# A change to a kernel

A Trainium2 kernel in Tile for eight cores. Each change is traced through the code before it is run; then its result is given, and at the end why.

## The inputs

From the reference program:

~~~python
kernel_name = 'mk_recurrent_d2_jaxref_r8_05c400'
~~~

The reference program's inputs, by name, type and shape, before any split over the cores:

~~~text
L0_attn_X: bfloat16 [4, 1024, 128]
L0_attn_W_qkv: bfloat16 [128, 3072]
L0_attn_W_out: bfloat16 [1024, 128]
L0_ffn_router_w: bfloat16 [8, 128]
L0_ffn_w_fc: bfloat16 [8, 512, 128]
L0_ffn_w_proj: bfloat16 [8, 128, 512]
L0_ffn_shared_fc: bfloat16 [512, 128]
L0_ffn_shared_proj: bfloat16 [128, 512]
L1_attn_dt: bfloat16 [64]
L1_attn_A: bfloat16 [64]
L1_attn_Bmat: bfloat16 [128, 64]
L1_attn_C: bfloat16 [64, 128]
L1_attn_D: bfloat16 [128]
L1_attn_norm_w: bfloat16 [128]
L1_ffn_w_gate: bfloat16 [352, 128]
L1_ffn_w_up: bfloat16 [352, 128]
L1_ffn_w_down: bfloat16 [128, 352]
~~~

## The kernel

This version passes the check below.

~~~python
import numpy as np
import concourse.bass as bass
from concourse import mybir
from concourse.masks import make_identity
F32 = mybir.dt.float32
F16 = mybir.dt.float16
BF = mybir.dt.bfloat16
U32 = mybir.dt.uint32
AL = mybir.AluOpType
AF = mybir.ActivationFunctionType
AX = mybir.AxisListType
H = 16
def input_shard_spec():
    chip = ("core_a", "core_b", "hbm")
    return {
        "L0_attn_X": (("core_a", "core_b"), None, None),
        "L0_ffn_w_fc": (chip, None, None),
        "L0_ffn_w_proj": (chip, None, None),
    }
def kernel(tc, ins, outs):
    nc = tc.nc
    out = outs[0]
    V, A, P, T, S = nc.vector, nc.scalar, nc.gpsimd, nc.tensor, nc.sync
    msk = np.zeros((8, 64, 1), np.float32)
    msk[1::2] = 1.0
    msk_d = nc.inline_tensor(msk)
    row0 = np.zeros((128, 2), np.float32)
    row0[1:, 0] = 1.0
    row0[0, 1] = 1.0
    row0_d = nc.inline_tensor(row0)
    from contextlib import ExitStack
    es = ExitStack()
    with es:
        cst = es.enter_context(tc.sbuf_pool(name="cst", bufs=1))
        wk = es.enter_context(tc.sbuf_pool(name="wk", bufs=2))
        qk = es.enter_context(tc.sbuf_pool(name="qk", bufs=3))
        ps = es.enter_context(tc.psum_pool(name="ps", bufs=1))
        wm = ExitStack()
        w2 = wm.enter_context(tc.sbuf_pool(name="w2", bufs=2))
        BANK = dict(mp=0, sc=0, tp=2, av=3, big=4, sp=4, up=4, y0=4, tt=5, gu0=6, ss=3, ua=0, ub=1)
        def big():
            return ps.tile([128, 2, 512], F32, name="big", bufs=2, offset=8192)
        def bank(tag, shape, dt, bufs=1):
            return ps.tile(shape, dt, name=tag, bufs=bufs, offset=BANK[tag] * 2048)
        X = ins["L0_attn_X"]
        x_all = cst.tile([128, 8, 128], BF, name="x_all")
        S.dma_start(out=x_all[:].rearrange("p (g i) d -> p g (i d)", i=2), in_=X[0, :, :].rearrange("(g p i) d -> p g (i d)", p=128, i=2))
        wfc = w2.tile([128, 2, 4, 128], BF, name="wfc", bufs=1)
        wpj = w2.tile([128, 2, 512], BF, name="wpj", bufs=1)
        S.dma_start(out=wfc[:, 0], in_=ins["L0_ffn_w_fc"][0, :, :].rearrange("(p c) d -> p c d", c=4))
        S.dma_start(out=wpj[:, 0, :], in_=ins["L0_ffn_w_proj"][0, :, :])
        wqkv = w2.tile([128, 3072], BF, name="wqkv", bufs=1)
        S.dma_start(out=wqkv[:], in_=ins["L0_attn_W_qkv"][:, :])
        r01 = cst.tile([128, 2], F32, name="r01")
        S.dma_start(out=r01[:], in_=row0_d[:, :])
        rw = cst.tile([8, 128], BF, name="rw")
        S.dma_start(out=rw[:], in_=ins["L0_ffn_router_w"][:, :])
        S.dma_start(out=wfc[:, 1], in_=ins["L0_ffn_shared_fc"][:, :].rearrange("(p c) d -> p c d", c=4))
        S.dma_start(out=wpj[:, 1, :], in_=ins["L0_ffn_shared_proj"][:, :])
        wg = cst.tile([128, 2, 3, 128], BF, name="wg")
        wd = cst.tile([128, 352], BF, name="wd")
        wout = cst.tile([128, 8, 128], BF, name="wout")
        sdt = cst.tile([64, 2], BF, name="sdt")
        dtb = cst.tile([128, 64], BF, name="dtb")
        bm = cst.tile([128, 64], BF, name="bm")
        cm = cst.tile([65, 128], BF, name="cm")
        nw = cst.tile([128, 1], BF, name="nw")
        mk = cst.tile([64, 1], F32, name="mk")
        def late_loads():
            for i, n in enumerate(("L1_ffn_w_gate", "L1_ffn_w_up")):
                S.dma_start(out=wg[:, i, 0:2, :], in_=ins[n][0:256, :].rearrange("(c p) d -> p c d", p=128))
                S.dma_start(out=wg[0:96, i, 2, :], in_=ins[n][256:352, :])
            S.dma_start(out=wd[:], in_=ins["L1_ffn_w_down"][:, :])
            S.dma_start(out=wout[:], in_=ins["L0_attn_W_out"][:, :].rearrange("(c p) d -> p c d", p=128))
            S.dma_start(out=sdt[:, 0:1], in_=ins["L1_attn_dt"][:].rearrange("(s o) -> s o", o=1))
            S.dma_start(out=sdt[:, 1:2], in_=ins["L1_attn_A"][:].rearrange("(s o) -> s o", o=1))
            S.dma_start(out=dtb[:], in_=ins["L1_attn_dt"][:].rearrange("(o s) -> o s", o=1).broadcast_to([128, 64]))
            S.dma_start(out=bm[:], in_=ins["L1_attn_Bmat"][:, :])
            S.dma_start(out=cm[0:64, :], in_=ins["L1_attn_C"][:, :])
            S.dma_start(out=cm[64:65, :], in_=ins["L1_attn_D"][:].rearrange("(o d) -> o d", o=1))
            S.dma_start(out=nw[:], in_=ins["L1_attn_norm_w"][:].rearrange("(d o) -> d o", o=1))
            S.dma_start(out=x_own[:], in_=X[0, :, :].rearrange("(t h p) d -> h p t d", h=2, p=128)[bass.ds(half, 1)].rearrange("h p t d -> (h p) t d"))
            S.dma_start(out=mk[:], in_=msk_d[bass.ds(pid, 1), :, :].rearrange("o p k -> (o p) k"))
        pid = nc.partition_id()
        half = pid % 2
        batch = pid // 2
        wz = cst.tile([128, 512], BF, name="wz")
        V.memset(wz[:], 0.0)
        wup = bank("av", [128, 512], F32)
        for i in range(8):
            T.matmul(wup[:], wz[:, 0:128], wz[:], start=True, stop=True)
        eps = cst.tile([128, 2], F32, name="eps")
        V.memset(eps[:, 0:1], 1e-5)
        V.memset(eps[:, 1:2], 1e-11)
        km = cst.tile([128, 1], F32, name="km")
        V.memset(km[:], -1.5 * 2.0**22)
        wu = cst.tile([128, 4], F32, name="wu")
        V.memset(wu[:], 1.0)
        A.activation(wu[:, 1:2], wu[:, 0:1], AF.Sqrt)
        idb = cst.tile([128, 128], BF, name="idb")
        make_identity(nc, idb[:])
        idh = cst.tile([128, 128], F16, name="idh")
        P.tensor_copy(idh[:], idb[:])
        mh = cst.tile([128, 8], F32, name="mh")
        P.memset(mh[:], -0.5)
        def rsqrt(dst, src, eps, n):
            if eps is not None:
                P.tensor_scalar(dst, src, eps, None, AL.add)
                src = dst
            P.tensor_tensor(dst, src, mh[:, 0:n], AL.pow)
        KM = 1.5 * 2.0**22
        def quant(dst, src, nb, tag, wk=wk, floor=1e-12, EA=V, EM=None, ES=V, act=False):
            n = nb * 16
            sv = src.rearrange("p (b k) -> p b k", k=16)
            am = wk.tile([128, nb], F32, name="q_am" + tag)
            V.tensor_reduce(am[:], sv, axis=AX.X, op=AL.max, apply_absolute_value=True)
            sc = wk.tile([128, nb], F32, name="q_sc" + tag)
            V.tensor_scalar(sc[:], am[:], 1.0 / 6.0, floor, AL.mult, AL.max)
            iv = wk.tile([128, nb], F32, name="q_iv" + tag)
            V.reciprocal(iv[:], sc[:])
            a = wk.tile([128, n], F32, name="q_a" + tag)
            av = a[:].rearrange("p (b k) -> p b k", k=16)
            EA.tensor_tensor(av, sv, iv[:].unsqueeze(2).broadcast_to([128, nb, 16]), AL.mult)
            e = wk.tile([128, n], U32, name="q_e" + tag)
            V.tensor_scalar(e[:], a[:].bitcast(U32), 0x7F800000, None, AL.bitwise_and)
            m = wk.tile([128, n], F32, name="q_m" + tag)
            if act:
                A.activation(m[:], e[:].bitcast(F32), AF.Relu, scale=KM, bias=km[:, 0:1])
            else:
                V.tensor_scalar(m[:], e[:].bitcast(F32), 1.0, KM, AL.max, AL.mult)
            t = wk.tile([128, n], F32, name="q_t" + tag)
            if act:
                V.scalar_tensor_tensor(t[:], m[:], KM, a[:], AL.add, AL.add)
                V.scalar_tensor_tensor(t[:], t[:], KM, m[:], AL.subtract, AL.subtract)
            else:
                ES.tensor_tensor(t[:], a[:], m[:], AL.add)
                ES.tensor_tensor(t[:], t[:], m[:], AL.subtract)
            return (EM or EA).tensor_tensor(dst.rearrange("p (b k) -> p b k", k=16), t[:].rearrange("p (b k) -> p b k", k=16), sc[:].unsqueeze(2).broadcast_to([128, nb, 16]), AL.mult)
        def quant2(dst, src, nb, wk):
            n = nb * 16
            tag = "s%d" % nb
            sv = src.rearrange("p (b k) -> p b k", k=16)
            tl = {}
            def one():
                for k in "m", "c", "i":
                    tl[k] = wk.tile([128, nb], F32, name="q_" + k + tag)
                V.tensor_reduce(tl["m"][:], sv, axis=AX.X, op=AL.max, apply_absolute_value=True)
                V.tensor_scalar(tl["c"][:], tl["m"][:], 1.0 / 6.0, 1e-12, AL.mult, AL.max)
                V.reciprocal(tl["i"][:], tl["c"][:])
                tl["a"] = wk.tile([128, n], F32, name="q_a" + tag)
                P.tensor_tensor(tl["a"][:].rearrange("p (b k) -> p b k", k=16), sv, tl["i"][:].unsqueeze(2).broadcast_to([128, nb, 16]), AL.mult)
            def two():
                a = tl["a"]
                e = wk.tile([128, n], U32, name="q_e" + tag)
                V.tensor_scalar(e[:], a[:].bitcast(U32), 0x7F800000, None, AL.bitwise_and)
                m = wk.tile([128, n], F32, name="q_mm" + tag)
                V.tensor_scalar(m[:], e[:].bitcast(F32), 1.0, KM, AL.max, AL.mult)
                P.tensor_tensor(a[:], a[:], m[:], AL.add)
                P.tensor_tensor(a[:], a[:], m[:], AL.subtract)
                P.tensor_tensor(dst.rearrange("p (b k) -> p b k", k=16), a[:].rearrange("p (b k) -> p b k", k=16), tl["c"][:].unsqueeze(2).broadcast_to([128, nb, 16]), AL.mult)
            return one, two
        xn = w2.tile([128, 8, 128], F16, name="xn", bufs=1)
        xnT = cst.tile([128, 8, 128], F16, name="xnT")
        kT = cst.tile([128, 1024], F16, name="kT")
        Vx = cst.tile([128, 8, 16, 65], F16, name="Vx")
        GT = cst.tile([128, 16, 128], F16, name="GT")
        attn = cst.tile([128, 4, 1024], F16, name="attn")
        attnT = cst.tile([128, 4, 8, 128], F16, name="attnT")
        g0 = cst.tile([128, 4, 128], F32, name="g0")
        rT = cst.tile([128, 8], BF, name="rT")
        wgT = cst.tile([128, 2, 352], F16, name="wgT")
        wdT = cst.tile([128, 3, 128], BF, name="wdT")
        V.memset(Vx[:, :, :, 64], 1.0)
        wall = w2.tile([128, 8, 8, 128], BF, name="wall", bufs=1)
        wmine = w2.tile([128, 8, 128], BF, name="wmine", bufs=1)
        wsh = w2.tile([128, 8, 128], BF, name="wsh", bufs=1)
        def turn(k, w):
            tw = big()[:].rearrange("p a b -> p (a b)").bitcast(BF).rearrange("p (c d) -> p c d", d=128)
            for c in range(4):
                T.transpose(tw[:, c, :], wfc[:, k, c, :], idb[:])
            for c in range(4):
                T.transpose(tw[:, 4 + c, :], wpj[:, k, :].rearrange("p (f c) -> p c f", c=4)[:, c, :], idb[:])
            A.copy(w[:, 0:4, :], tw[:, 0:4, :])
            return A.copy(w[:, 4:8, :], tw[:, 4:8, :])
        wv3 = wqkv[:].rearrange("p (h d j) -> p j h d", d=64, j=3)
        gmine = w2.tile([128, 2, 128], F16, name="gmine", bufs=1)
        def g_own():
            wo = w2.tile([128, 2, 128], BF, name="wo", bufs=1)
            P.tensor_copy(wo[:], wqkv[:, bass.ds(pid * 384, 384)].rearrange("p (x j) -> p j x", j=3)[:, 0:2, :])
            tq = bank("tp", [128, 2, 128], BF)
            for j in range(2):
                T.transpose(tq[:, j, :], wo[:, j, :], idb[:])
            wT2 = w2.tile([128, 2, 128], BF, name="wT2", bufs=1)
            A.mul(wT2[:, 0, :], tq[:, 0, :], 0.125)
            A.copy(wT2[:, 1, :], tq[:, 1, :])
            gq = big()
            for z in range(2):
                T.matmul(gq[:, z, 0:128], wT2[z * 64:z * 64 + 64, 0, :], wT2[z * 64:z * 64 + 64, 1, :], start=True, stop=True)
            g00 = wk.tile([128, 2], F32, name="g00")
            V.tensor_copy(g00[:], gq[:, :, 0])
            V.tensor_tensor(gmine[:], gq[:, :, 0:128], g00[:].unsqueeze(2).broadcast_to([128, 2, 128]), AL.subtract)
        turned = turn(0, wmine)
        for hf in range(2):
            mv = wk.tile([128, 4, 2], F32, name="mv%d" % hf)
            st = wk.tile([128, 4, 6], F32, name="st%d" % hf)
            for t in range(4):
                V.bn_stats(st[:, t, :], x_all[:, hf * 4 + t, :])
            for t in range(4):
                V.bn_aggr(mv[:, t, :], st[:, t, :])
            sd = wk.tile([128, 4], F32, name="sd%d" % hf)
            A.activation(sd[:], mv[:, :, 1], AF.Sqrt, bias=eps[:, 0:1])
            rs = wk.tile([128, 4], F32, name="rs%d" % hf)
            V.reciprocal(rs[:], sd[:])
            nm_ = wk.tile([128, 4], F32, name="nm%d" % hf)
            V.scalar_tensor_tensor(nm_[:], mv[:, :, 0], -1.0, rs[:], AL.mult, AL.mult)
            for t in range(4):
                k = hf * 4 + t
                if t < 3:
                    V.tensor_scalar(xn[:, k, :], x_all[:, k, :], mv[:, t, 0:1], rs[:, t:t + 1], AL.subtract, AL.mult)
                else:
                    A.activation(xn[:, k, :], x_all[:, k, :], AF.Identity, scale=rs[:, t:t + 1], bias=nm_[:, t:t + 1])
            tp = bank("mp", [128, 4, 128], F16, 2)
            for t in range(4):
                T.transpose(tp[:, t, :], xn[:, hf * 4 + t, :], idh[:])
            V.tensor_copy(xnT[:, hf * 4:hf * 4 + 4, :], tp[:])
        with tc.issue_after(turned.ins):
            A.activation(wu[:, 2:3], xn[:, 7, 0:1], AF.Exp, scale=0.0)
        xqT = cst.tile([128, 4, 128], F16, name="xqT")
        V.tensor_copy(xqT[:].rearrange("p t (k i) -> p t i k", i=2), xnT[:, :, bass.ds(half * 64, 64)].rearrange("p (t i) k -> p t i k", i=2))
        x_own = cst.tile([128, 4, 128], BF, name="x_own")
        qrhs = xqT[:].rearrange("p t k -> p (t k)")
        tr = bank("tp", [128, 8], BF)
        T.transpose(tr[:], rw[:], idb[0:8, 0:8])
        V.tensor_copy(rT[:], tr[:])
        lg = bank("tp", [128, 4, 8], F32)
        for t in range(4):
            T.matmul(lg[:, t, :], xqT[:, t, :], rT[:], start=True, stop=True)
        l = wk.tile([128, 4, 8], F32, name="l")
        V.tensor_copy(l[:], lg[:])
        lm = wk.tile([128, 4, 8], F32, name="lm")
        for t in range(4):
            V.max(lm[:, t, :], l[:, t, :])
        ld = wk.tile([128, 4, 8], F32, name="ld")
        V.tensor_tensor(ld[:], l[:], lm[:, :, 0:1].broadcast_to([128, 4, 8]), AL.subtract)
        sel = wk.tile([128, 4, 8], F32, name="sel")
        V.tensor_tensor(sel[:], l[:], lm[:, :, 1:2].broadcast_to([128, 4, 8]), AL.is_ge)
        ex = wk.tile([128, 4, 8], F32, name="ex")
        A.activation(ex[:], ld[:], AF.Exp)
        eh = wk.tile([128, 4, 8], F32, name="eh")
        A.activation(eh[:], ld[:], AF.Exp, scale=0.5)
        rr = wk.tile([128, 4, 8], F32, name="rr")
        V.tensor_tensor(rr[:], eh[:], sel[:], AL.mult)
        zs = wk.tile([128, 4], F32, name="zs")
        V.tensor_reduce(zs[:], ex[:], axis=AX.X, op=AL.add)
        V.tensor_tensor(ex[:], ex[:], sel[:], AL.mult)
        z2 = wk.tile([128, 4], F32, name="z2")
        V.tensor_reduce(z2[:], ex[:], axis=AX.X, op=AL.add)
        zf = wk.tile([128, 4], F32, name="zf")
        V.tensor_scalar(zf[:], zs[:], 1e-9, None, AL.mult)
        V.tensor_tensor(z2[:], z2[:], zf[:], AL.max)
        rden = wk.tile([128, 4], F32, name="rden")
        rsqrt(rden[:], z2[:], None, 4)
        rw_ = wk.tile([128, 8, 4], F16, name="rw_")
        V.tensor_tensor(rw_[:].rearrange("p e t -> p t e"), rr[:], rden[:].unsqueeze(2).broadcast_to([128, 4, 8]), AL.mult)
        V.tensor_scalar(kT[:], xnT[:].rearrange("p t k -> p (t k)"), r01[:, 0:1], r01[:, 1:2], AL.mult, AL.add)
        g_own()
        with tc.collective(replica_groups=[list(range(8))], shared_outs=[wall[:], GT[:]], sems=2) as cc:
            i0 = cc.remote_dma_broadcast_einops(wall[:].rearrange("p r c d -> p r (c d)"), wmine[:].rearrange("p c d -> p (c d)"), remote_sem=cc.sems[0], repeat="R p f -> S p R f")
            i1 = cc.remote_dma_broadcast_einops(GT[:].rearrange("p (r z) i -> p r (z i)", z=2), gmine[:].rearrange("p z i -> p (z i)"), remote_sem=cc.sems[1], repeat="R p f -> S p R f")
            cc.wait_inc(cc.sems[0], i0, acquire=[wall[:]])
            cc.wait_inc(cc.sems[1], i1, acquire=[GT[:]])
        turn(1, wsh)
        R = w2.tile([128, 8, 512], F16, name="R", bufs=1)
        rwT = w2.tile([32, 128], F16, name="rwT", bufs=1)
        def rows():
            tr2 = bank("tp", [32, 128], F16)
            T.transpose(tr2[:], rw_[:].rearrange("p e t -> p (e t)"), idh[:])
            V.tensor_copy(rwT[:], tr2[:])
            rd = nc.dram_tensor("rw_rows", (8, 512), F16, kind="Internal")
            S.dma_start(out=rd[:, :].rearrange("e (t p) -> (e t) p", p=128), in_=rwT[:])
            for e0 in range(2, 8, 2):
                last_R = S.dma_start(out=R[:, e0:e0 + 2, :].rearrange("p e k -> p (e k)"), in_=rd[e0:e0 + 2, :].rearrange("(o e) k -> o (e k)", o=1).broadcast_to([128, 1024]))
            with tc.issue_after(last_R.ins):
                late_loads()
        def vproj(t):
            if t % 2 == 0:
                vp = big()
                for n in range(2):
                    T.matmul(vp[:, n, :], xnT[:, t, :], wv3[:, 2, n * 8:(n + 1) * 8, :], start=True, stop=True)
                A.copy(Vx[:, t, :, 0:64], vp[:].rearrange("p n (h d) -> p (n h) d", d=64))
                return
            for n in range(2):
                vp = bank("mp", [128, 512], F32, 2)
                T.matmul(vp[:], xnT[:, t, :], wv3[:, 2, n * 8:(n + 1) * 8, :], start=True, stop=True)
                V.tensor_copy(Vx[:, t, n * 8:(n + 1) * 8, 0:64], vp[:].rearrange("p (h d) -> p h d", d=64))
        qs, nms, avs, pTs = {}, {}, {}, {}
        last_mm = [None]
        HP = H // 2
        def prep_q(s):
            t, hp = divmod(s, HP)
            qp = bank("tp", [128, 256], F32)
            for z in range(2):
                T.matmul(qp[:, z * 128:(z + 1) * 128], GT[:, 2 * hp + z, :], xqT[:, t, :], start=True, stop=True)
            qs[s] = qk.tile([128, 256], F16, name="qh", bufs=7)
            A.copy(qs[s][:], qp[:])
            nms[s] = qk.tile([128, 2], F16, name="nm", bufs=4)
        def maxpass1(s, i):
            m2 = qk.tile([128, 2], F32, name="m2")
            for n in range(2):
                mp = bank("mp", [128, 512], F32, 2)
                T.matmul(mp[:], qs[s][:, i * 128:(i + 1) * 128], kT[:, n * 512:(n + 1) * 512], start=True, stop=True)
                V.tensor_reduce(m2[:, n:n + 1], mp[:], axis=AX.X, op=AL.max)
            V.tensor_reduce(nms[s][:, i:i + 1], m2[:], axis=AX.X, op=AL.max, negate=True)
        def maxpass(s, i):
            mp = big()
            for n in range(2):
                T.matmul(mp[:, n, :], qs[s][:, i * 128:(i + 1) * 128], kT[:, n * 512:(n + 1) * 512], start=True, stop=True)
            return V.tensor_reduce(nms[s][:, i:i + 1], mp[:].rearrange("p n k -> p (n k)"), axis=AX.X, op=AL.max, negate=True)
        def maxfin(s):
            for i in range(2):
                S.dma_start(out=qs[s][0:1, i * 128:(i + 1) * 128], in_=nms[s][:, i:i + 1])
        def score(s, u):
            sc = bank("sc", [128, 2, 256], F32, 2)
            for i in range(2):
                kt = u * 2 + i
                last_mm[0] = T.matmul(sc[:, i, :], kT[:, kt * 128:(kt + 1) * 128], qs[s][:], start=True, stop=True)
            return A.activation(pTs[s][:, u * 2:u * 2 + 2, :], sc[:], AF.Exp)
        def avpass(s, i):
            if i == 0:
                avs[s] = bank("av", [128, 2, 65], F32)
            for kt in range(8):
                T.matmul(avs[s][:, i, :], pTs[s][:, kt, i * 128:(i + 1) * 128], Vx[:, kt, 2 * (s % HP) + i, :], start=(kt == 0), stop=(kt == 7), skip_group_check=True)
        def avfin(s, eng=None):
            t, hp = divmod(s, HP)
            av = avs.pop(s)
            rc = qk.tile([128, 2], F32, name="rc")
            V.reciprocal(rc[:], av[:, :, 64])
            if eng is V or s % 2 == 0:
                V.tensor_tensor(attn[:, t, hp * 128:(hp + 1) * 128].rearrange("p (z d) -> p z d", z=2), av[:, :, 0:64], rc[:].unsqueeze(2).broadcast_to([128, 2, 64]), AL.mult)
            else:
                for i in range(2):
                    A.mul(attn[:, t, (2 * hp + i) * 64:(2 * hp + i + 1) * 64], av[:, i, 0:64], rc[:, i:i + 1])
            del pTs[s]
        def attn_T(t, cs, eng=None):
            ta = bank("tp", [128, 2, 128], F16)
            for i, c in enumerate(cs):
                T.transpose(ta[:, i, :], attn[:, t, c * 128:(c + 1) * 128], idh[:])
            n = len(cs)
            if eng is V:
                V.tensor_copy(attnT[:, t, cs[0]:cs[0] + n, :], ta[:, 0:n])
            else:
                A.copy(attnT[:, t, cs[0]:cs[0] + n, :], ta[:, 0:n])
        y = bank("av", [128, 4, 128], F32)
        order = [8] + list(range(8))
        wts = {}
        last_pool = [None]
        def moe_x(e):
            if e == 8:
                wts[e] = (wsh, qrhs)
                return
            xsT = w2.tile([128, 512], F16, name="xsT", bufs=3)
            if e < 2:
                rp = bank("tp", [128, 4, 128], F32)
                for t in range(4):
                    T.matmul(rp[:, t, :], idh[0:32, e * 4 + t:e * 4 + t + 1].broadcast_to([32, 128]), rwT[:], start=True, stop=True)
                V.tensor_tensor(xsT[:], rp[:].rearrange("p t k -> p (t k)"), qrhs, AL.mult)
            else:
                last_pool[0] = P.tensor_tensor(xsT[:], qrhs, R[:, e, :], AL.mult)
            wts[e] = (wall[:, e], xsT[:])
        moe_x(order[0])
        for n, e in enumerate(order):
            if 1 < n < 8:
                moe_x(order[n + 1])
            w, rhs = wts.pop(e)
            hs = w2.tile([128, 4, 512], F16, name="hs")
            hq = w2.tile([128, 4, 512], F16, name="hq")
            for c2 in range(2):
                z = big()
                for i in range(2):
                    T.matmul(z[:, i, :], w[:, c2 * 2 + i, :], rhs, start=True, stop=True)
                sl = slice(c2 * 2, c2 * 2 + 2)
                A.activation(hs[:, sl, :], z[:], AF.Relu)
                V.tensor_tensor(hq[:, sl, :], hs[:, sl, :], hs[:, sl, :], AL.mult)
            if n == 0:
                for t in range(4):
                    vproj(t)
                rows()
                for t in range(4, 8):
                    vproj(t)
                moe_x(order[1])
                moe_x(order[2])
            if 2 <= n < 8:
                if n % 2 == 0:
                    prep_q(n // 2 - 1)
                maxpass1(n // 2 - 1, n % 2)
                if n % 2 == 1:
                    maxfin(n // 2 - 1)
            if n == 7:
                prep_q(3)
            for c in range(4):
                for t in range(4):
                    T.matmul(y[:, t, :], hq[:, c, t * 128:(t + 1) * 128], w[:, 4 + c, :],
                             start=(n == 0 and c == 0 and t == 0), stop=(n == 8 and c == 3), skip_group_check=True)
        yf = w2.tile([128, 4, 128], F32, name="yf")
        V.tensor_scalar(yf[:], y[:], 0.5, None, AL.mult)
        th = w2.tile([128, 4, 128], F32, name="th")
        A.activation(th[:], yf[:], AF.Tanh)
        P.tensor_scalar(th[:], th[:], 1.0, None, AL.add)
        P.tensor_tensor(g0[:], th[:], yf[:], AL.mult)
        wm.close()
        pt = es.enter_context(tc.sbuf_pool(name="pt", bufs=3, reuse_waits="tile"))
        w4 = es.enter_context(tc.sbuf_pool(name="w4", bufs=1, reuse_waits="tile"))
        wgq = cst.tile([128, 2, 3, 128], F16, name="wgq")
        wdq = cst.tile([128, 384], BF, name="wdq")
        def consts(i):
            if i < 2:
                P.memset(wg[96:128, i, 2, :], 0.0)
                quant(wgq[:, i].rearrange("p c d -> p (c d)"), wg[:, i].rearrange("p c d -> p (c d)"), 24, "w", w4, EA=P, ES=P)
            else:
                P.memset(wdq[:, 352:384], 0.0)
                for t in range(4):
                    P.memset(hq2[t][:, 352:384], 0.0)
                quant(wdq[:, 0:352], wd[:], 22, "w", w4, EA=P, ES=P)
        def consts_T(i):
            if i < 2:
                tg = bank("tp", [128, 3, 128], F16)
                for c in range(3):
                    T.transpose(tg[:, c, :], wgq[:, i, c, :], idh[:])
                A.copy(wgT[:, i, :], tg[:].rearrange("p c d -> p (c d)")[:, 0:352])
                return
            td = bank("tp", [128, 3, 128], BF)
            for c in range(3):
                T.transpose(td[:, c, :], wdq[:, c * 128:(c + 1) * 128], idb[:])
            A.copy(wdT[:], td[:])
        hq2 = [cst.tile([128, 384], BF, name="hq2_%d" % t) for t in range(4)]
        nwf = cst.tile([128, 1], F32, name="nwf")
        bms = cst.tile([128, 64], F16, name="bms")
        sf = cst.tile([64, 4], F32, name="sf")
        ab = cst.tile([64, 128], F32, name="ab")
        ap = cst.tile([64, 128], F32, name="ap")
        zz = cst.tile([64, 128], F32, name="zz")
        xst = cst.tile([65, 4, 128], F16, name="xst")
        aph = cst.tile([64, 128], F16, name="aph")
        cs = cst.tile([64, 4, 128], F16, name="cs")
        sb = cst.tile([64, 8], F32, name="sb")
        ee = cst.tile([64, 6], F32, name="ee")
        k1 = cst.tile([64, 1], F32, name="k1")
        base = cst.tile([64, 1], F32, name="base")
        c3 = cst.tile([64, 1], F32, name="c3")
        stl = [cst.tile([64, 3 if i == 0 else 1], F32, name="stl%d" % i) for i in range(2)]
        sall = [cst.tile([64, 8, 3 if i == 0 else 1], F32, name="sall%d" % i) for i in range(2)]
        mine = [cst.tile([128, 128], BF, name="mine%d" % i) for i in range(4)]
        every = [cst.tile([128, 8, 128], BF, name="every%d" % i) for i in range(4)]
        def ssm_consts():
            P.tensor_copy(nwf[:], nw[:])
            dtf = cst.tile([128, 64], F32, name="dtf")
            A.activation(dtf[:], dtb[:], AF.Tanh, scale=0.5)
            P.tensor_scalar(dtf[:], dtf[:], 0.5, 0.5, AL.mult, AL.add)
            P.tensor_tensor(dtf[:], dtf[:], bm[:], AL.mult)
            P.tensor_scalar(bms[:], dtf[:], nwf[:], None, AL.mult)
            A.activation(sf[:, 0:1], sdt[:, 0:1], AF.Tanh, scale=0.5)
            P.tensor_scalar(sf[:, 0:1], sf[:, 0:1], 0.5, 0.5, AL.mult, AL.add)
            A.activation(sf[:, 1:2], sdt[:, 1:2], AF.Abs)
            P.tensor_tensor(sf[:, 2:3], sf[:, 0:1], sf[:, 1:2], AL.mult)
            A.activation(sf[:, 3:4], sf[:, 2:3], AF.Exp, scale=-1.0)
            P.memset(ab[:], 1.0)
            P.tensor_scalar(ab[:], ab[:], sf[:, 3:4], None, AL.mult)
            P.memset(zz[:], 0.0)
            P.memset(xst[64:65, :, :], 1.0)
            V.tensor_tensor_scan(ap[:], ab[:], zz[:], 1.0, AL.mult, AL.add)
            P.tensor_copy(aph[:], ap[:])
            P.tensor_scalar(k1[:], ap[:, 127:128], -1.0, None, AL.add)
            P.tensor_tensor(k1[:], k1[:], mk[:], AL.mult)
            P.tensor_scalar(k1[:], k1[:], 1.0, None, AL.add)
            P.memset(sb[:], 0.0)
        x2 = cst.tile([128, 4, 128], F32, name="x2")
        xn2 = cst.tile([128, 4, 128], F32, name="xn2")
        un = w4.tile([128, 4, 128], F16, name="un")
        uT = w4.tile([128, 4, 128], F16, name="uT")
        xq = w4.tile([128, 4, 128], F16, name="xq")
        xq2T = w4.tile([128, 4, 128], F16, name="xq2T")
        stt = cst.tile([64, 4, 128], F32, name="stt")
        gt = cst.tile([128, 4, 128], F32, name="gt")
        mvA = wk.tile([128, 2, 2], F32, name="mvA", bufs=1)
        rsA = wk.tile([128, 2, 2], F32, name="rsA", bufs=1)
        def wout_mm(sp, t, cs):
            for c in cs:
                T.matmul(sp[:], attnT[:, t, c, :], wout[:, c, :], start=(c == 0), stop=(c == 7), skip_group_check=True)
        def stats(t, mv):
            st = wk.tile([128, 6], F32, name="stb")
            V.bn_stats(st[:], x2[:, t, :])
            V.bn_aggr(mv[:], st[:])
        def scan(t):
            up = bank("tp" if t < 3 else "up", [64, 128], F32)
            T.matmul(up[:], bms[:], uT[:, t, :], start=True, stop=True)
            V.tensor_tensor_scan(stt[:, t, :], ab[:], up[:], 0.0, AL.mult, AL.add)
        def states(t):
            A.copy(xst[0:64, t, :], stt[:, t, :])
        def exchange(i):
            inc = cc.remote_dma_broadcast_einops(sall[i][:], stl[i][:], remote_sem=cc.sems[i], repeat="R p f -> S p R f")
            cc.wait_inc(cc.sems[i], inc, acquire=[sall[i][:]])
        def carry():
            V.tensor_copy(ee[:].rearrange("p (t h) -> p h t", h=2), sall[0][:].rearrange("p (b h) t -> p b h t", h=2)[:, bass.ds(batch, 1), :, :].rearrange("p b h t -> p (b h) t"))
            V.tensor_tensor_scan(sb[:, 1:7], ap[:, 127:128].broadcast_to([64, 6]), ee[:], 0.0, AL.mult, AL.add)
            V.tensor_tensor(base[:], sb[:, 6:7], k1[:], AL.mult)
            for t in range(3):
                A.mul(cs[:, t, :], cm[0:64, :], sb[:].rearrange("p (t h) -> p t h", h=2)[:, t, bass.ds(half, 1)])
        def ss_mm(t):
            ss = bank("ss" if t == 3 else ("ua", "ub")[t % 2], [128, 128], F32)
            T.matmul(ss[:], xst[:, t, :], cm[:], start=True, stop=False)
            T.matmul(ss[:], aph[:], cs[:, t, :], start=False, stop=True)
            return ss
        def send(t, p0=0, p1=128, k=None):
            k = 2 + t if k is None else k
            inc = cc.remote_dma_broadcast_einops(every[t][p0:p1], mine[t][p0:p1], remote_sem=cc.sems[k], repeat="R p f -> S p R f")
            return k, inc, t, p0, p1
        def store(sent, eng):
            k, inc, t, p0, p1 = sent
            cc.wait_inc(cc.sems[k], inc, acquire=[every[t][p0:p1]])
            ov = out[:, :, :].rearrange("b (t h p) f -> p t h b f", t=4, h=2)
            for h in range(2):
                (S if h == 0 else eng).dma_start(out=ov[p0:p1, t, h], in_=every[t][p0:p1].rearrange("p (b h) f -> p h b f", h=2)[:, h])
        def fin(t):
            ss = ss_mm(t)
            sv = wk.tile([128, 128], F32, name="ssv")
            A.copy(sv[:], ss[:])
            P.tensor_tensor(gt[:, t, :], sv[:], gt[:, t, :], AL.mult)
            P.tensor_tensor(mine[t][:], gt[:, t, :], x2[:, t, :], AL.add)
        class Tail:
            def __init__(self, t):
                self.t = t
                self.qx = quant2(xq[:, t, :], xn2[:, t, :], 8, w4)
                self.steps = [self.s1, self.s2, self.s3, self.s4, self.s5, self.s6, self.s7, self.s8]
            def s1(self):
                t = self.t
                sp = bank("tp", [128, 128], F32)
                wout_mm(sp, t, range(8))
                V.tensor_tensor(x2[:, t, :], sp[:], g0[:, t, :], AL.mult)
                P.tensor_tensor(x2[:, t, :], x2[:, t, :], x_own[:, t, :], AL.add)
            def s2(self):
                t = self.t
                mv = wk.tile([128, 2], F32, name="mvt")
                stats(t, mv)
                rs = wk.tile([128, 2], F32, name="rst")
                P.tensor_scalar(rs[:, 0:1], mv[:, 1:2], 1e-5, None, AL.add)
                P.tensor_scalar(rs[:, 1:2], mv[:, 1:2], 1.0 + 1e-6, 1e-11, AL.mult, AL.add)
                P.tensor_tensor(rs[:], rs[:], mh[:, 0:2], AL.pow)
                P.tensor_scalar(xn2[:, t, :], x2[:, t, :], mv[:, 0:1], rs[:, 0:1], AL.subtract, AL.mult)
                P.tensor_scalar(un[:, t, :], x2[:, t, :], mv[:, 0:1], rs[:, 1:2], AL.subtract, AL.mult)
            def s3(self):
                self.qx[0]()
            def s4(self):
                t = self.t
                self.qx[1]()
                tu = bank("tp", [128, 128], F16)
                T.transpose(tu[:], un[:, t, :], idh[:])
                A.copy(uT[:, t, :], tu[:])
                scan(t)
                states(t)
                if t == 2:
                    P.tensor_copy(stl[0][:], stt[:, 0:3, 127])
                    exchange(0)
            def s5(self):
                t = self.t
                tq2 = bank("tp", [128, 128], F16)
                T.transpose(tq2[:], xq[:, t, :], idh[:])
                A.copy(xq2T[:, t, :], tq2[:])
                gp = bank("tp", [128, 352], F32)
                T.matmul(gp[:], xq2T[:, t, :], wgT[:, 0, :], start=True, stop=True)
                th = wk.tile([128, 352], F32, name="thA")
                A.activation(th[:], gp[:], AF.Tanh, scale=0.5)
                V.scalar_tensor_tensor(th[:], th[:], 1.0, gp[:], AL.add, AL.mult)
                gp = bank("tp", [128, 352], F32)
                T.matmul(gp[:], xq2T[:, t, :], wgT[:, 1, :], start=True, stop=True)
                V.scalar_tensor_tensor(th[:], th[:], 0.5, gp[:], AL.mult, AL.mult)
                self.qh = quant2(hq2[t][:, 0:352], th[:], 22, w4)
            def s6(self):
                self.qh[0]()
            def s7(self):
                self.qh[1]()
            def s8(self):
                t = self.t
                th3 = bank("ua" if t == 2 else "tp", [128, 3, 128], BF)
                for c in range(3):
                    T.transpose(th3[:, c, :], hq2[t][:, c * 128:(c + 1) * 128], idb[:])
                hT = wk.tile([128, 3, 128], BF, name="hT")
                A.copy(hT[:], th3[:])
                yp = bank("ub" if t == 2 else "tp", [128, 128], F32)
                for c in range(3):
                    T.matmul(yp[:], hT[:, c, :], wdT[:, c, :], start=(c == 0), stop=(c == 2))
                th = wk.tile([128, 128], F32, name="thy")
                A.activation(th[:], yp[:], AF.Tanh, scale=0.5)
                A.mul(gt[:, t, :], yp[:], 0.5)
                P.tensor_scalar(th[:], th[:], 1.0, None, AL.add)
                return P.tensor_tensor(gt[:, t, :], gt[:, t, :], th[:], AL.mult)
        NS = 4 * HP
        tails = [Tail(t) for t in range(3)]
        plan = {}
        for t in range(3):
            for f, o in zip(tails[t].steps, (0, 1, 3, 4, 6, 7, 9, 11) if t < 2 else (0, 1, 2, 3, 5, 6)):
                plan.setdefault(HP * (t + 1) + o, []).append(f)
        sent = {}
        def fin01(t):
            fin(t)
            sent[t] = send(t)
            store(sent[t], S)
        plan[30].append(carry)
        cc = es.enter_context(tc.collective(replica_groups=[list(range(8))], shared_outs=[x[:] for x in sall + every], sems=7))
        for s_ in range(NS):
            pTs[s_] = pt.tile([128, 8, 256], BF, name="pT")
            last_exp = score(s_, 0)
            if s_ > 0:
                avpass(s_ - 1, 0)
            if s_ + 4 < NS:
                prep_q(s_ + 4)
            last_exp = score(s_, 1)
            if s_ > 0:
                avpass(s_ - 1, 1)
                avfin(s_ - 1)
            if s_ + 3 < NS:
                last_max = maxpass(s_ + 3, 0)
            last_exp = score(s_, 2)
            if s_ + 3 < NS:
                last_max = maxpass(s_ + 3, 1)
            last_exp = score(s_, 3)
            if s_ + 3 < NS:
                maxfin(s_ + 3)
            if s_ >= 2 and s_ % 2 == 0:
                attn_T((s_ - 2) // HP, [(s_ - 2) % HP, (s_ - 2) % HP + 1])
            if s_ in (3, 5, 7, 9):
                with tc.issue_after(last_exp.ins), tc.issue_after(last_max.ins), tc.issue_after(last_pool[0].ins):
                    if s_ == 3:
                        ssm_consts()
                    else:
                        consts((s_ - 5) // 2)
            if s_ in (9, 11, 13):
                consts_T((s_ - 9) // 2)
            for f in plan.get(s_, ()):
                with tc.issue_after(last_exp.ins), tc.issue_after(last_mm[0].ins), tc.issue_after(last_max.ins):
                    f()
        A.activation(wu[:, 3:4], pTs[NS - 1][:, 7, 255:256], AF.Sqrt, scale=0.0, bias=eps[:, 0:1])
        tails[2].s7()
        sp = bank("sp", [128, 128], F32)
        wout_mm(sp, 3, range(6))
        avpass(NS - 1, 0)
        avpass(NS - 1, 1)
        avfin(NS - 1, V)
        attn_T(3, [6, 7], V)
        wout_mm(sp, 3, [6, 7])
        V.tensor_tensor(x2[:, 3, :], sp[:], g0[:, 3, :], AL.mult)
        V.tensor_tensor(x2[:, 3, :], x2[:, 3, :], x_own[:, 3, :], AL.add)
        mv = wk.tile([128, 2], F32, name="mvb")
        stats(3, mv)
        sd = wk.tile([128, 2], F32, name="sdb")
        fin01(0)
        fin01(1)
        A.activation(sd[:, 0:1], mv[:, 1:2], AF.Sqrt, bias=eps[:, 0:1])
        A.activation(sd[:, 1:2], mv[:, 1:2], AF.Sqrt, scale=1.0 + 1e-6, bias=eps[:, 1:2])
        rs = wk.tile([128, 2], F32, name="rsb")
        V.reciprocal(rs[:, 0:1], sd[:, 0:1])
        V.reciprocal(rs[:, 1:2], sd[:, 1:2])
        nb_ = wk.tile([128, 1], F32, name="nb_")
        V.scalar_tensor_tensor(nb_[:], mv[:, 0:1], -1.0, rs[:, 1:2], AL.mult, AL.mult)
        A.activation(un[:, 3, :], x2[:, 3, :], AF.Identity, scale=rs[:, 1:2], bias=nb_[:])
        V.tensor_scalar(xn2[:, 3, :], x2[:, 3, :], mv[:, 0:1], rs[:, 0:1], AL.subtract, AL.mult)
        tu = bank("tp", [128, 128], F16)
        T.transpose(tu[:], un[:, 3, :], idh[:])
        last_uT = A.copy(uT[:, 3, :], tu[:])
        with tc.issue_after(last_uT.ins):
            A.activation(wu[:, 3:4], sd[:, 1:2], AF.Silu, scale=0.0)
        scan(3)
        V.tensor_copy(stl[1][:], stt[:, 3, 127:128])
        exchange(1)
        states(3)
        with tc.issue_after(cc.triggers[-1].ins):
            tails[2].s8()
        if True:
            for z in range(2):
                quant(xq[:, 3, z * 64:(z + 1) * 64], xn2[:, 3, z * 64:(z + 1) * 64], 4, "x%d" % z)
            tq2 = bank("tt", [128, 128], F16)
            T.transpose(tq2[:], xq[:, 3, :], idh[:])
            A.copy(xq2T[:, 3, :], tq2[:])
            gu = bank("gu0", [128, 2, 512], F32)
            T.matmul(gu[:, 0, 0:352], xq2T[:, 3, :], wgT[:, 0, :], start=True, stop=True)
            T.matmul(gu[:, 1, 0:352], xq2T[:, 3, :], wgT[:, 1, :], start=True, stop=True)
            sg = wk.tile([128, 352], F32, name="sg")
            hh = wk.tile([128, 352], F32, name="hh")
            halves = ((0, 192), (192, 352))
            for f0, f1 in halves:
                last_sg = A.activation(sg[:, f0:f1], gu[:, 0, f0:f1], AF.Silu)
                V.tensor_tensor(hh[:, f0:f1], sg[:, f0:f1], gu[:, 1, f0:f1], AL.mult)
            fin(2)
            sent[2] = send(2)
            store(sent[2], S)
            for z, (f0, f1) in enumerate(halves):
                quant(hq2[3][:, f0:f1], hh[:, f0:f1], (f1 - f0) // 16, "h%d" % z)
            A.activation(c3[:], sall[1][:].rearrange("p (b h) o -> p b (h o)", h=2)[:, bass.ds(batch, 1), 0], AF.Identity, scale=mk[:], bias=base[:])
            last_cs = A.mul(cs[:, 3, :], cm[0:64, :], c3[:])
            ss = ss_mm(3)
            th3 = bank("tt", [128, 3, 128], BF)
            for c in range(3):
                T.transpose(th3[:, c, :], hq2[3][:, c * 128:(c + 1) * 128], idb[:])
            hT = wk.tile([128, 3, 128], BF, name="hT")
            with tc.issue_after(last_cs.ins):
                A.copy(hT[:], th3[:])
            y2 = bank("y0", [128, 128], F32)
            for c in range(3):
                T.matmul(y2[:], hT[:, c, :], wdT[:, c, :], start=(c == 0), stop=(c == 2))
            A.activation(gt[:, 3, :], y2[:], AF.Silu)
            V.tensor_tensor(gt[:, 3, :], ss[:], gt[:, 3, :], AL.mult)
            V.tensor_tensor(mine[3][:], gt[:, 3, :], x2[:, 3, :], AL.add)
            sa, sb_ = send(3, 0, 64, 5), send(3, 64, 128, 6)
            store(sa, A)
            store(sb_, A)
~~~

## The check

Each version is built for the chip and then run in the instruction-level simulator with its race detector on. The run must end, and the outputs must be finite and agree with the reference within bounds. A version can fail by a data race, a semaphore race, a deadlock, NaN or inf, wrong values, a read of memory that it has not written, or a refusal by the build. The simulator fills memory that was never written with NaN and refuses most reads of bytes that still belong to an earlier tile. Tile gives a tile its slot at its first write; tiles of one tag take their slots in the order in which the code first writes them, while other ready work may be reordered; a deadlock over slots is found when the kernel is built. The race detector takes semaphore waits and drains, with what follows from them, as order. Queue order serves between TensorE's matmuls and transposes, except in the row-tile case below; on another engine it does not order a compute instruction's write after an earlier compute instruction's read, whatever the distance. It also counts as data races, when nothing orders them, two engines on one PSUM bank and 32-partition quadrant, reads included; two matmuls from different row tiles of one tiling mode into one bank and quadrant; and two Pool instructions in which different Q7 cores both read or both write the same 16 partitions, the cores being counted from each operand's start partition. A wait on an engine's compute instruction covers its earlier compute instructions. Most reads of SBUF or PSUM bytes last written under another tensor's name are refused, padding included.

## Change 1, to the kernel above

~~~diff
--- before.py
+++ after.py
@@ -37,7 +37,7 @@
         ps = es.enter_context(tc.psum_pool(name="ps", bufs=1))
         wm = ExitStack()
         w2 = wm.enter_context(tc.sbuf_pool(name="w2", bufs=2))
-        BANK = dict(mp=0, sc=0, tp=2, av=3, big=4, sp=4, up=4, y0=4, tt=5, gu0=6, ss=3, ua=0, ub=1)
+        BANK = dict(mp=0, qp=0, ta=1, tp=2, av=3, big=4, sp=4, up=4, y0=4, tt=5, gu0=6, ss=3, ua=0, ub=1)
         def big():
             return ps.tile([128, 2, 512], F32, name="big", bufs=2, offset=8192)
         def bank(tag, shape, dt, bufs=1):
@@ -196,9 +196,40 @@
             gq = big()
             for z in range(2):
                 T.matmul(gq[:, z, 0:128], wT2[z * 64:z * 64 + 64, 0, :], wT2[z * 64:z * 64 + 64, 1, :], start=True, stop=True)
+            A.copy(gN[:], gq[:, :, 0:128])
             g00 = wk.tile([128, 2], F32, name="g00")
             V.tensor_copy(g00[:], gq[:, :, 0])
             V.tensor_tensor(gmine[:], gq[:, :, 0:128], g00[:].unsqueeze(2).broadcast_to([128, 2, 128]), AL.subtract)
+        SAFE = 70.0
+        gN = w2.tile([128, 2, 128], F16, name="gN", bufs=1)
+        nmine = w2.tile([128, 2], F32, name="nmine", bufs=1)
+        nall = w2.tile([128, 8, 2], F32, name="nall", bufs=1)
+        ones = cst.tile([128, 128], F32, name="ones")
+        P.memset(ones[:], 1.0)
+        flag = cst.tile([128, 1], mybir.dt.int32, name="flag")
+        e0 = cst.tile([1, 128], F16, name="e0")
+        P.memset(e0[:], 0.0)
+        P.memset(e0[:, 0:1], 1.0)
+        negm = cst.tile([1, 64, 128], F16, name="negm")
+        P.memset(negm[:], 0.0)
+        def norms():
+            src = gN
+            for i in range(2):
+                mm = bank("tp", [128, 2, 128], F32)
+                for z in range(2):
+                    T.matmul(mm[:, z, :], src[:, z, :], src[:, z, :], start=True, stop=True)
+                if i == 0:
+                    src = w2.tile([128, 2, 128], F16, name="mN", bufs=1)
+                    V.tensor_copy(src[:], mm[:])
+            sqm = w2.tile([128, 2, 128], F32, name="sqm", bufs=1)
+            A.activation(sqm[:], mm[:], AF.Square)
+            V.tensor_reduce(nmine[:], sqm[:], axis=AX.X, op=AL.add)
+        def check_norms():
+            tot = bank("tp", [128, 16], F32)
+            T.matmul(tot[:], ones[:], nall[:].rearrange("p r z -> p (r z)"), start=True, stop=True)
+            ok = wk.tile([128, 16], F32, name="ok")
+            V.tensor_scalar(ok[:], tot[:], (SAFE / 128.0) ** 8, None, AL.is_le)
+            V.tensor_reduce(flag[:], ok[:], axis=AX.X, op=AL.min)
         turned = turn(0, wmine)
         for hf in range(2):
             mv = wk.tile([128, 4, 2], F32, name="mv%d" % hf)
@@ -264,12 +295,15 @@
         V.tensor_tensor(rw_[:].rearrange("p e t -> p t e"), rr[:], rden[:].unsqueeze(2).broadcast_to([128, 4, 8]), AL.mult)
         V.tensor_scalar(kT[:], xnT[:].rearrange("p t k -> p (t k)"), r01[:, 0:1], r01[:, 1:2], AL.mult, AL.add)
         g_own()
-        with tc.collective(replica_groups=[list(range(8))], shared_outs=[wall[:], GT[:]], sems=2) as cc:
+        with tc.collective(replica_groups=[list(range(8))], shared_outs=[wall[:], GT[:], nall[:]], sems=3) as cc:
             i0 = cc.remote_dma_broadcast_einops(wall[:].rearrange("p r c d -> p r (c d)"), wmine[:].rearrange("p c d -> p (c d)"), remote_sem=cc.sems[0], repeat="R p f -> S p R f")
             i1 = cc.remote_dma_broadcast_einops(GT[:].rearrange("p (r z) i -> p r (z i)", z=2), gmine[:].rearrange("p z i -> p (z i)"), remote_sem=cc.sems[1], repeat="R p f -> S p R f")
+            turn(1, wsh)
+            norms()
+            i2 = cc.remote_dma_broadcast_einops(nall[:], nmine[:], remote_sem=cc.sems[2], repeat="R p f -> S p R f")
             cc.wait_inc(cc.sems[0], i0, acquire=[wall[:]])
             cc.wait_inc(cc.sems[1], i1, acquire=[GT[:]])
-        turn(1, wsh)
+            cc.wait_inc(cc.sems[2], i2, acquire=[nall[:]])
         R = w2.tile([128, 8, 512], F16, name="R", bufs=1)
         rwT = w2.tile([32, 128], F16, name="rwT", bufs=1)
         def rows():
@@ -293,63 +327,58 @@
                 vp = bank("mp", [128, 512], F32, 2)
                 T.matmul(vp[:], xnT[:, t, :], wv3[:, 2, n * 8:(n + 1) * 8, :], start=True, stop=True)
                 V.tensor_copy(Vx[:, t, n * 8:(n + 1) * 8, 0:64], vp[:].rearrange("p (h d) -> p h d", d=64))
-        qs, nms, avs, pTs = {}, {}, {}, {}
+        qs, avs, pTs = {}, {}, {}
         last_mm = [None]
         HP = H // 2
         def prep_q(s):
             t, hp = divmod(s, HP)
-            qp = bank("tp", [128, 256], F32)
+            qp = bank("qp", [128, 256], F32)
+            T.matmul(qp[:], e0[:], negm[:, t * 16 + 2 * hp:t * 16 + 2 * hp + 2, :].rearrange("p h k -> p (h k)"), start=True, stop=False, skip_group_check=True)
             for z in range(2):
-                T.matmul(qp[:, z * 128:(z + 1) * 128], GT[:, 2 * hp + z, :], xqT[:, t, :], start=True, stop=True)
+                T.matmul(qp[:, z * 128:(z + 1) * 128], GT[:, 2 * hp + z, :], xqT[:, t, :], start=False, stop=True, skip_group_check=True)
             qs[s] = qk.tile([128, 256], F16, name="qh", bufs=7)
-            A.copy(qs[s][:], qp[:])
-            nms[s] = qk.tile([128, 2], F16, name="nm", bufs=4)
-        def maxpass1(s, i):
-            m2 = qk.tile([128, 2], F32, name="m2")
-            for n in range(2):
-                mp = bank("mp", [128, 512], F32, 2)
-                T.matmul(mp[:], qs[s][:, i * 128:(i + 1) * 128], kT[:, n * 512:(n + 1) * 512], start=True, stop=True)
-                V.tensor_reduce(m2[:, n:n + 1], mp[:], axis=AX.X, op=AL.max)
-            V.tensor_reduce(nms[s][:, i:i + 1], m2[:], axis=AX.X, op=AL.max, negate=True)
-        def maxpass(s, i):
-            mp = big()
-            for n in range(2):
-                T.matmul(mp[:, n, :], qs[s][:, i * 128:(i + 1) * 128], kT[:, n * 512:(n + 1) * 512], start=True, stop=True)
-            return V.tensor_reduce(nms[s][:, i:i + 1], mp[:].rearrange("p n k -> p (n k)"), axis=AX.X, op=AL.max, negate=True)
-        def maxfin(s):
-            for i in range(2):
-                S.dma_start(out=qs[s][0:1, i * 128:(i + 1) * 128], in_=nms[s][:, i:i + 1])
+            V.tensor_copy(qs[s][:], qp[:])
+        def true_max():
+            nms = w4.tile([128, 64], F16, name="nms")
+            for i in range(64):
+                t, h = divmod(i, 16)
+                qp = bank("tp", [128, 128], F32)
+                T.matmul(qp[:], GT[:, h, :], xqT[:, t, :], start=True, stop=True)
+                qh = w4.tile([128, 128], F16, name="qm")
+                A.copy(qh[:], qp[:])
+                mp = big()
+                for n in range(2):
+                    T.matmul(mp[:, n, :], qh[:], kT[:, n * 512:(n + 1) * 512], start=True, stop=True)
+                V.tensor_reduce(nms[:, i:i + 1], mp[:].rearrange("p n k -> p (n k)"), axis=AX.X, op=AL.max, negate=True)
+            tn = bank("tp", [64, 128], F16)
+            T.transpose(tn[:], nms[:], idh[:])
+            nT = w4.tile([64, 128], F16, name="nT")
+            A.copy(nT[:], tn[:])
+            S.dma_start(out=negm[:], in_=nT[:])
         def score(s, u):
-            sc = bank("sc", [128, 2, 256], F32, 2)
-            for i in range(2):
-                kt = u * 2 + i
-                last_mm[0] = T.matmul(sc[:, i, :], kT[:, kt * 128:(kt + 1) * 128], qs[s][:], start=True, stop=True)
-            return A.activation(pTs[s][:, u * 2:u * 2 + 2, :], sc[:], AF.Exp)
+            sc = big()
+            sv = sc[:].rearrange("p a (b q) -> p (a b) q", q=256)
+            for i in range(4):
+                kt = u * 4 + i
+                last_mm[0] = T.matmul(sv[:, i, :], kT[:, kt * 128:(kt + 1) * 128], qs[s][:], start=True, stop=True)
+            return A.activation(pTs[s][:, u * 4:u * 4 + 4, :], sv, AF.Exp)
         def avpass(s, i):
             if i == 0:
                 avs[s] = bank("av", [128, 2, 65], F32)
             for kt in range(8):
                 T.matmul(avs[s][:, i, :], pTs[s][:, kt, i * 128:(i + 1) * 128], Vx[:, kt, 2 * (s % HP) + i, :], start=(kt == 0), stop=(kt == 7), skip_group_check=True)
-        def avfin(s, eng=None):
+        def avfin(s):
             t, hp = divmod(s, HP)
             av = avs.pop(s)
             rc = qk.tile([128, 2], F32, name="rc")
             V.reciprocal(rc[:], av[:, :, 64])
-            if eng is V or s % 2 == 0:
-                V.tensor_tensor(attn[:, t, hp * 128:(hp + 1) * 128].rearrange("p (z d) -> p z d", z=2), av[:, :, 0:64], rc[:].unsqueeze(2).broadcast_to([128, 2, 64]), AL.mult)
-            else:
-                for i in range(2):
-                    A.mul(attn[:, t, (2 * hp + i) * 64:(2 * hp + i + 1) * 64], av[:, i, 0:64], rc[:, i:i + 1])
+            V.tensor_tensor(attn[:, t, hp * 128:(hp + 1) * 128].rearrange("p (z d) -> p z d", z=2), av[:, :, 0:64], rc[:].unsqueeze(2).broadcast_to([128, 2, 64]), AL.mult)
             del pTs[s]
-        def attn_T(t, cs, eng=None):
-            ta = bank("tp", [128, 2, 128], F16)
+        def attn_T(t, cs):
+            ta = bank("ta", [128, 2, 128], F16)
             for i, c in enumerate(cs):
                 T.transpose(ta[:, i, :], attn[:, t, c * 128:(c + 1) * 128], idh[:])
-            n = len(cs)
-            if eng is V:
-                V.tensor_copy(attnT[:, t, cs[0]:cs[0] + n, :], ta[:, 0:n])
-            else:
-                A.copy(attnT[:, t, cs[0]:cs[0] + n, :], ta[:, 0:n])
+            V.tensor_copy(attnT[:, t, cs[0]:cs[0] + len(cs), :], ta[:])
         y = bank("av", [128, 4, 128], F32)
         order = [8] + list(range(8))
         wts = {}
@@ -389,14 +418,8 @@
                     vproj(t)
                 moe_x(order[1])
                 moe_x(order[2])
-            if 2 <= n < 8:
-                if n % 2 == 0:
-                    prep_q(n // 2 - 1)
-                maxpass1(n // 2 - 1, n % 2)
-                if n % 2 == 1:
-                    maxfin(n // 2 - 1)
-            if n == 7:
-                prep_q(3)
+            if n == 5:
+                check_norms()
             for c in range(4):
                 for t in range(4):
                     T.matmul(y[:, t, :], hq[:, c, t * 128:(t + 1) * 128], w[:, 4 + c, :],
@@ -432,6 +455,11 @@
             for c in range(3):
                 T.transpose(td[:, c, :], wdq[:, c * 128:(c + 1) * 128], idb[:])
             A.copy(wdT[:], td[:])
+        safe = nc.values_load(flag[0:1, 0:1], min_val=0, max_val=1)
+        with tc.If(safe == 0):
+            true_max()
+        for s_ in range(4):
+            prep_q(s_)
         hq2 = [cst.tile([128, 384], BF, name="hq2_%d" % t) for t in range(4)]
         nwf = cst.tile([128, 1], F32, name="nwf")
         bms = cst.tile([128, 64], F16, name="bms")
@@ -617,18 +645,10 @@
             if s_ > 0:
                 avpass(s_ - 1, 1)
                 avfin(s_ - 1)
-            if s_ + 3 < NS:
-                last_max = maxpass(s_ + 3, 0)
-            last_exp = score(s_, 2)
-            if s_ + 3 < NS:
-                last_max = maxpass(s_ + 3, 1)
-            last_exp = score(s_, 3)
-            if s_ + 3 < NS:
-                maxfin(s_ + 3)
             if s_ >= 2 and s_ % 2 == 0:
                 attn_T((s_ - 2) // HP, [(s_ - 2) % HP, (s_ - 2) % HP + 1])
             if s_ in (3, 5, 7, 9):
-                with tc.issue_after(last_exp.ins), tc.issue_after(last_max.ins), tc.issue_after(last_pool[0].ins):
+                with tc.issue_after(last_exp.ins), tc.issue_after(last_pool[0].ins):
                     if s_ == 3:
                         ssm_consts()
                     else:
@@ -636,7 +656,7 @@
             if s_ in (9, 11, 13):
                 consts_T((s_ - 9) // 2)
             for f in plan.get(s_, ()):
-                with tc.issue_after(last_exp.ins), tc.issue_after(last_mm[0].ins), tc.issue_after(last_max.ins):
+                with tc.issue_after(last_exp.ins), tc.issue_after(last_mm[0].ins):
                     f()
         A.activation(wu[:, 3:4], pTs[NS - 1][:, 7, 255:256], AF.Sqrt, scale=0.0, bias=eps[:, 0:1])
         tails[2].s7()
@@ -644,8 +664,8 @@
         wout_mm(sp, 3, range(6))
         avpass(NS - 1, 0)
         avpass(NS - 1, 1)
-        avfin(NS - 1, V)
-        attn_T(3, [6, 7], V)
+        avfin(NS - 1)
+        attn_T(3, [6, 7])
         wout_mm(sp, 3, [6, 7])
         V.tensor_tensor(x2[:, 3, :], sp[:], g0[:, 3, :], AL.mult)
         V.tensor_tensor(x2[:, 3, :], x2[:, 3, :], x_own[:, 3, :], AL.add)
~~~

### Trace

1. Hunks in order. `BANK` loses `sc` and gains `qp=0`, `ta=1`. `g_own` copies `gq` to `gN`. New tiles: `gN`, `nmine`, `nall`, `ones`, `flag`, `e0`, `negm`, with functions `norms` and `check_norms`. The first collective gets a third semaphore and shared output `nall`, and `turn(1, wsh)` and `norms()` move inside it. `prep_q` seeds from `negm`. Both max passes and `maxfin` go; `true_max` arrives. `score` uses `big()`. `avfin` and `attn_T` use VectorE only. The MoE loop loses prep and max work and gains `check_norms()` at n == 5. `values_load`, `tc.If` and four `prep_q` calls follow `consts_T`. The attention loop drops max work and the `last_max` edges.

2. Does SBUF still hold it? `negm` is 64·128·2 = 16384 bytes per partition although it has one partition. With tiles rounded up to 32 bytes, `cst` was 83840; adding 512 + 32 + 256 + 16384 gives 101024. `wk` comes to 32320 with `ok`; `qk` is 3584 + 96 = 3680. `w2` was 70400 (`wall` 16384, `R` 8192, `hs` 8192, `hq` 8192, `wqkv` 6144, `yf` and `th` 8192, the rest 15104); with `gN`, `nmine`, `nall`, `mN`, `sqm` it is 72544. The sum is 209568. The Trainium skill's SBUF page gives about 208 KiB usable. It fits by about 3,200. After `wm.close()`, `pt` takes 12288 and `w4` about 17 KiB, less than `w2`.

3. The `gq` banks have two reading engines, `A.copy(gN[:], gq[:, :, 0:128])` and VectorE's two reads. The PSUM page counts reads against reads as a collision. Within one tile, Tile serializes two engines on one bank, so the pair is ordered. `gN` is bound before `g_own()` is called.

4. `norms`, trip 0: `mm` in bank 2 gets GᵀG per z, and VectorE copies it to fp16 `mN`. Trip 1: the single `tp` slot frees after that copy; `mm` gets M². `Square` and an add reduction give row sums of ‖M²‖² in fp32. Both z matmuls use start=True in one bank. Does the second damage the first? It clears bits, not data, and nothing accumulates later.

5. Is `nall` written before use? `i2` sends `nmine` [128,2] into [128,8,2], the shape pattern `sall` uses, and `cc.wait_inc(cc.sems[2], i2, acquire=[nall[:]])` precedes `check_norms`. `sems=3` covers index 2, and each send has its own semaphore. Could the collective stall on `norms`? `norms` and `turn(1, wsh)` need only local `gN`, `wfc`, `wpj`, `tp` and `big`, none of which waits for a peer. No cycle forms.

6. `check_norms`: an fp32 matmul of `ones` by 16 columns, both operands SBUF fp32, sums over the partitions. `is_le` gives 1.0 or 0.0; min into int32 `flag` is 1 only if all sixteen heads pass. The sum is at least σ⁸, and a normalised row has norm near √128, so a score is bounded by 128σ ≤ 70. exp(70) is about 2.5e30, and 1024 of them about 2.6e33, inside fp32 and bf16 range; exp(-70) is normal too. No inf on the safe branch.

7. Does the seed reach the right row? `gmine` subtracts column 0, so GT output row 0 is zero, and `kT` row 0 is 1 through `r01`. `e0` holds 1 in column 0 only, so the K=1 matmul adds `negm[0, t*16+2hp+z, :]` to row 0 and zeros elsewhere. It starts the bank over all 256 columns; the two GT matmuls have start=False on the two halves and accumulate. `e0` and `negm` are fully memset. A K=1 row tile and a 128-row matmul meet in one bank. They are not two row tiles of one mode, and `ss_mm` already mixes 65 and 64 rows.

8. `true_max`, i = 0, 17, 63: (t,h) = (0,0), (1,1), (3,15). Column i of `nms` is written each trip, 64 columns in all, then transposed to [64,128], so row i lands at `negm[0, i, :]`, matching step 7's index. `qm` has one slot, freed when its two matmuls finish. The maximum excludes the seed because row 0 of `qh` is zero. The DMA pairs [64,128] with [1,64,128], equal in element count; the removed `maxfin` paired [128,1] with [1,128]. `prep_q` follows the block and reads `negm`, so Tile orders it after the DMA if the branch is taken.

9. Does the `If` hold a slot that outside work needs? `tp`, `big`, `nms`, `qm`, `nT` are acquired and last read inside the block; earlier `tp` and `big` owners have their readers before it. `wm` closes before it. The flag comes from data all cores share, so the cores take the same branch, and no collective is open there. The `issue_after(last_pool[0].ins)` edges point back before the block, hence are met.

10. `score`: `sv` is [128,4,256] over two banks. u = 0 covers kt 0..3, u = 1 covers 4..7, so all eight blocks of `pT` are written. Each bank takes two start=True groups that never accumulate, and ScalarE's exp reads after all four. `big` alternates banks 4-5 and 6-7.

11. Overlapping offsets: `qp` shares bank 0 with `mp` and `ua`, `ta` bank 1 with the second `mp` slot and `ub`. `mp` ends with `vproj(7)`, before `prep_q(0)`. The last `prep_q` is 31, at s_ = 27; `ua`/`ub` first appear in `fin01` after the loop and after `attn_T(3, [6, 7])`. `sp` in bank 4 follows the last exps of s_ = 31. Distinct live tiles on one address wait on each other's release, and each tile releases without needing a later one.

12. Queries: `prep_q(0..3)` precede the loop, then s_ = 0 makes 4 and s_ = 27 makes 31; `qh` has seven slots, at most five live. With `maxfin` gone, no DMA writes `qs`, so for `qs` score waits only on VectorE's copy. No remaining line names `last_max`, `nms` outside `true_max`, or `sc` as a tag.

13. Chunks: at s_ = 2, `attn_T(0, [0, 1])` reads heads from `avfin(0)` and `avfin(1)`, both issued. At s_ = 10, (s_-2) = 8 gives t = 1, chunks 0 and 1. The final call takes 6 and 7 after `avfin(31)`. `ta` is fully written before its full copy.

14. Weighing: no certain fault appears. The riskiest new access is `negm`, conditionally written inside `tc.If` and read by the K=1 matmul; its memset and the tracked dependency of `prep_q` on the DMA close it. The thin SBUF margin and the builder's handling of `values_load` and `If` remain the main doubts. The forecast is that the version will pass.

Verdict before the run: it passes the check (chance of passing: 73 in 100).

### Result

The version passed the check.

## Why change 1 passed

A near version produced NaN or inf:

~~~text
concourse.bass_interp.WorkerFailure: Worker process crashed during simulation: 1 (exit code 1), 2 (exit code 1), 3 (exit code 1), 4 (exit code 1), 5 (exit code 1), 6 (exit code 1), 7 (exit code 1), 8 (exit code 1)
Worker 1 raised bass_rust.NonfiniteError: rc_1364 has 8192 nonfinite elements, 50%
(The other workers' errors are in this exception's `raised`, and on stderr.)
~~~

From that version to this one:

~~~diff
--- before.py
+++ after.py
@@ -334,7 +334,7 @@
             t, hp = divmod(s, HP)
             qp = bank("qp", [128, 256], F32)
+            T.matmul(qp[:], e0[:], negm[:, t * 16 + 2 * hp:t * 16 + 2 * hp + 2, :].rearrange("p h k -> p (h k)"), start=True, stop=False, skip_group_check=True)
             for z in range(2):
-                T.matmul(qp[:, z * 128:(z + 1) * 128], GT[:, 2 * hp + z, :], xqT[:, t, :], start=True, stop=False, skip_group_check=True)
-            T.matmul(qp[:], e0[:], negm[:, t * 16 + 2 * hp:t * 16 + 2 * hp + 2, :].rearrange("p h k -> p (h k)"), start=False, stop=True, skip_group_check=True)
+                T.matmul(qp[:, z * 128:(z + 1) * 128], GT[:, 2 * hp + z, :], xqT[:, t, :], start=False, stop=True, skip_group_check=True)
             qs[s] = qk.tile([128, 256], F16, name="qh", bufs=7)
             V.tensor_copy(qs[s][:], qp[:])
~~~

The fragile place is the three-matmul accumulation into one bank in `prep_q`. On trn2 a start=True matmul clears the has_written bits of its whole 2 KiB bank over the quadrants it writes, though not the data. Here only the first matmul, `T.matmul(qp[:], e0[:], negm[...], start=True, ...)`, clears; it covers all 256 columns and sets their bits, and the two `GT` matmuls with start=False then add to 128 columns each.

In the near version both `GT` matmuls had start=True and the `negm` matmul came last with start=False. The z = 1 clear removed the bits of the z = 0 columns, so the last matmul overwrote those columns instead of adding. With `negm` zero on the safe branch, or with only row 0 nonzero on the other, the z = 0 head's queries lose every `GT` contribution. If the maximum was in `negm`, its scores become that bare negative seed and exp can underflow to zero, so `V.reciprocal(rc[:], av[:, :, 64])` gives inf. On the safe branch those scores are all zero, every exp is 1 and the sum is 1024, which is wrong but finite, so the nonfinite values point to the other branch. `rc` itself has 256 elements, but `avfin` reads it broadcast to [128, 2, 64], which is 16384; the message's "8192 nonfinite elements, 50%" fits 128·64, one of the two heads on all 128 partitions. Which head it is, the message does not print. The overwrite of the z = 0 head is certain from the skill page's rule, and a count of exactly one head in two agrees with it.

The trace in hindsight. Step 7 decided it: one start over all 256 columns, then two start=False matmuls on the halves. It named the order but not the clear that a later start=True would make, which the near version shows. Step 4 weighed the same clear for `mm` and was right that it does no harm there, because each of its two groups is a single matmul. The pass settles step 14's doubts about space, `values_load` and the `If` in the simulator; the chip is not run. Step 7 closed the one-partition matmul beside 128 rows partly by analogy with `ss_mm`.

To carry over. When a seed matmul is added to a PSUM bank that several column groups share, check that no later matmul there has start=True while a group in the bank is still to be added to, because each one clears the written bits of the whole bank on its quadrants.
